# Start-up order, per-batch expert choice, deeper early gather prefetch, and second-group routing moved one trip earlier in the decoder/MoE kernel

A Trainium2 kernel in raw Bass, reviewed for correctness before it was run.

## The reference

~~~python
import numpy as np
import jax
import jax.numpy as jnp
def _softmax(x, axis=-1):
    return jax.nn.softmax(x, axis=axis)
def _gelu(x):
    return jax.nn.gelu(x, approximate=True)
def _silu(x):
    return jax.nn.silu(x)
def _sigmoid(x):
    return jax.nn.sigmoid(x)
def _layernorm(x, axis=-1, eps=1e-05):
    m = jnp.mean(x, axis=axis, keepdims=True)
    v = jnp.var(x, axis=axis, keepdims=True)
    return (x - m) / jnp.sqrt(v + eps)
def _scatter_add(tgt, idx, src, axis=0):
    return tgt.at[idx].add(src)
def _segment_sum(src, seg, n):
    return jax.ops.segment_sum(src, seg, n)
kernel_name = 'mk_decoder_preln_d1_seqx_r4_b50ccf'
def setup_inputs(seed: int=0):
    np.random.seed(seed)
    _w = jnp.asarray
    def _rec_inputs():
        import jax
        import jax.numpy as jnp
        _rk = jax.random.key(seed)
        x = 0.0003765 + 1 * jax.random.normal(jax.random.fold_in(_rk, 1), (8, 256, 256), jnp.float32)
        _lenS = 256 - jax.random.randint(jax.random.fold_in(_rk, 7), (8,), 0, max(1, 256 // 4) + 1, jnp.int32)
        _lenS2 = 256 - jax.random.randint(jax.random.fold_in(_rk, 8), (8,), 0, max(1, 256 // 4) + 1, jnp.int32)
        _ctx_1024P = jax.random.normal(jax.random.fold_in(_rk, 11), (8, 16, 256), jnp.float32)
        _ctx_1024c = jax.random.dirichlet(jax.random.fold_in(_rk, 511), 0.3 * jnp.ones((16,), jnp.float32), (8, 256))
        _ctx_1024t = jnp.einsum('bsk,bkd->bsd', _ctx_1024c, _ctx_1024P)
        _ctx_1024t = _ctx_1024t * jax.lax.rsqrt(jnp.mean(jnp.square(_ctx_1024t)) + 1e-12) * 0.953939
        ctx_1024 = -0.000292821 + 1.00034 * (_ctx_1024t + 0.3 * jax.random.normal(jax.random.fold_in(_rk, 611), (8, 256, 256), jnp.float32))
        _validS = jnp.arange(256)[None, :] < _lenS[:, None]
        _validS2 = jnp.arange(256)[None, :] < _lenS2[:, None]
        _causal = jnp.tril(jnp.ones((256, 256), dtype=bool))
        mask_1x1xSxS2_ik0 = jnp.where(jnp.broadcast_to(_validS2[0:1, None, None, :], (1, 1, 256, 256)), 0, 1).astype(jnp.int32)
        return (x, ctx_1024, mask_1x1xSxS2_ik0)
    x, ctx_1024, mask_1x1xSxS2_ik0 = _rec_inputs()
    def _L0_attn_setup():
        import jax, jax.numpy as jnp
        import numpy as np
        B, S, D = (4, 512, 256)
        GAMMA = 1.0
        key = jax.random.key(seed)
        ks = jax.random.split(key, 9)
        scale = 1.0 / np.sqrt(D)
        return {'x': jax.random.normal(ks[0], (B, S, D), dtype=jnp.float32), 'Wq': jax.random.normal(ks[1], (D, D), dtype=jnp.float32) * scale, 'bq': jax.random.normal(ks[2], (D,), dtype=jnp.float32) * 0.01, 'Wk': jax.random.normal(ks[3], (D, D), dtype=jnp.float32) * scale, 'bk': jax.random.normal(ks[4], (D,), dtype=jnp.float32) * 0.01, 'Wv': jax.random.normal(ks[5], (D, D), dtype=jnp.float32) * scale, 'bv': jax.random.normal(ks[6], (D,), dtype=jnp.float32) * 0.01, 'Wo': jax.random.normal(ks[7], (D, D), dtype=jnp.float32) * scale, 'bo': jax.random.normal(ks[8], (D,), dtype=jnp.float32) * 0.01}
    _L0_attn_all = _L0_attn_setup()
    _L0_attn_in = {k: v for k, v in _L0_attn_all.items() if k in ('Wq', 'bq', 'Wk', 'bk', 'Wv', 'bv', 'Wo', 'bo')}
    del _L0_attn_all
    def _L0_xattn_setup():
        import jax, jax.numpy as jnp
        import numpy as np
        HEADS = 16
        key = jax.random.key(seed)
        ks = jax.random.split(key, 8)
        N, S, E = (2, 512, 256)
        scale = 1.0 / np.sqrt(E)
        inp = {'values': jax.random.normal(ks[0], (N, S, E), jnp.float32), 'keys': jax.random.normal(ks[1], (N, S, E), jnp.float32), 'query': jax.random.normal(ks[2], (N, S, E), jnp.float32), 'mask': jnp.tril(jnp.ones((1, 1, S, S), jnp.int32)), 'Wv': jax.random.normal(ks[3], (E, E), jnp.float32) * scale, 'bv': jnp.zeros((E,), jnp.float32), 'Wk': jax.random.normal(ks[4], (E, E), jnp.float32) * scale, 'bk': jnp.zeros((E,), jnp.float32), 'Wq': jax.random.normal(ks[5], (E, E), jnp.float32) * scale, 'bq': jnp.zeros((E,), jnp.float32), 'Wo': jax.random.normal(ks[6], (E, E), jnp.float32) * scale, 'bo': jnp.zeros((E,), jnp.float32)}
        return inp
    _L0_xattn_all = _L0_xattn_setup()
    _L0_xattn_in = {k: v for k, v in _L0_xattn_all.items() if k in ('Wv', 'bv', 'Wk', 'bk', 'Wq', 'bq', 'Wo', 'bo')}
    del _L0_xattn_all
    def _L0_ffn_setup():
        import jax, jax.numpy as jnp
        import numpy as np
        D_MODEL, D_FF, N_EXPERTS, TOP_K = (256, 1024, 8, 2)
        key = jax.random.key(seed)
        k0, k1, k2, k3 = jax.random.split(key, 4)
        x = jax.random.normal(k0, (2, 512, D_MODEL), dtype=jnp.float32)
        Wg = jax.random.normal(k1, (D_MODEL, N_EXPERTS), dtype=jnp.float32) * 0.02
        W1 = jax.random.normal(k2, (N_EXPERTS, D_MODEL, D_FF), dtype=jnp.float32) * 0.02
        b1 = jnp.zeros((N_EXPERTS, D_FF), dtype=jnp.float32)
        W2 = jax.random.normal(k3, (N_EXPERTS, D_FF, D_MODEL), dtype=jnp.float32) * 0.02
        b2 = jnp.zeros((N_EXPERTS, D_MODEL), dtype=jnp.float32)
        return {'x': x, 'Wg': Wg, 'W1': W1, 'b1': b1, 'W2': W2, 'b2': b2}
    _L0_ffn_all = _L0_ffn_setup()
    _L0_ffn_in = {k: v for k, v in _L0_ffn_all.items() if k in ('Wg', 'W1', 'b1', 'W2', 'b2')}
    del _L0_ffn_all
    return {'x': x, 'ctx_1024': ctx_1024, 'mask_1x1xSxS2_ik0': mask_1x1xSxS2_ik0, 'L0_attn_Wq': _L0_attn_in['Wq'], 'L0_attn_bq': _L0_attn_in['bq'], 'L0_attn_Wk': _L0_attn_in['Wk'], 'L0_attn_bk': _L0_attn_in['bk'], 'L0_attn_Wv': _L0_attn_in['Wv'], 'L0_attn_bv': _L0_attn_in['bv'], 'L0_attn_Wo': _L0_attn_in['Wo'], 'L0_attn_bo': _L0_attn_in['bo'], 'L0_xattn_Wv': _L0_xattn_in['Wv'], 'L0_xattn_bv': _L0_xattn_in['bv'], 'L0_xattn_Wk': _L0_xattn_in['Wk'], 'L0_xattn_bk': _L0_xattn_in['bk'], 'L0_xattn_Wq': _L0_xattn_in['Wq'], 'L0_xattn_bq': _L0_xattn_in['bq'], 'L0_xattn_Wo': _L0_xattn_in['Wo'], 'L0_xattn_bo': _L0_xattn_in['bo'], 'L0_ffn_Wg': _L0_ffn_in['Wg'], 'L0_ffn_W1': _L0_ffn_in['W1'], 'L0_ffn_b1': _L0_ffn_in['b1'], 'L0_ffn_W2': _L0_ffn_in['W2'], 'L0_ffn_b2': _L0_ffn_in['b2']}
def reference(x, ctx_1024, mask_1x1xSxS2_ik0, L0_attn_Wq, L0_attn_bq, L0_attn_Wk, L0_attn_bk, L0_attn_Wv, L0_attn_bv, L0_attn_Wo, L0_attn_bo, L0_xattn_Wv, L0_xattn_bv, L0_xattn_Wk, L0_xattn_bk, L0_xattn_Wq, L0_xattn_bq, L0_xattn_Wo, L0_xattn_bo, L0_ffn_Wg, L0_ffn_W1, L0_ffn_b1, L0_ffn_W2, L0_ffn_b2):
    import jax
    import jax.numpy as jnp
    def _L0_attn_ref(x, Wq, bq, Wk, bk, Wv, bv, Wo, bo):
        import jax, jax.numpy as jnp
        import numpy as np
        B, S, D = (4, 512, 256)
        GAMMA = 1.0
        q = x @ Wq + bq
        k = x @ Wk + bk
        v = x @ Wv + bv
        q_sq = jnp.sum(q * q, axis=-1)
        k_sq = jnp.sum(k * k, axis=-1)
        qk = jnp.einsum('bqd,bkd->bqk', q, k)
        dist_sq = q_sq[:, :, None] + k_sq[:, None, :] - 2.0 * qk
        scores = jnp.exp(-GAMMA * dist_sq)
        attn = jax.nn.softmax(scores, axis=-1)
        out = jnp.einsum('bqk,bkd->bqd', attn, v)
        return out @ Wo + bo
    def _L0_xattn_ref(values, keys, query, mask, Wv, bv, Wk, bk, Wq, bq, Wo, bo):
        import jax, jax.numpy as jnp
        import numpy as np
        HEADS = 16
        N, Lq, E = query.shape
        H = HEADS
        D = E // H
        v = (values @ Wv + bv).reshape(N, -1, H, D)
        k = (keys @ Wk + bk).reshape(N, -1, H, D)
        q = (query @ Wq + bq).reshape(N, Lq, H, D)
        energy = jnp.einsum('nqhd,nkhd->nhqk', q, k)
        neg = jnp.finfo(energy.dtype).min
        energy = jnp.where(mask == 0, neg, energy)
        attn = jax.nn.softmax(energy / jnp.sqrt(jnp.asarray(D, energy.dtype)), axis=-1)
        out = jnp.einsum('nhqk,nkhd->nqhd', attn, v).reshape(N, Lq, E)
        return out @ Wo + bo
    def _L0_ffn_ref(x, Wg, W1, b1, W2, b2):
        import jax, jax.numpy as jnp
        import numpy as np
        D_MODEL, D_FF, N_EXPERTS, TOP_K = (256, 1024, 8, 2)
        B = x.shape[:-1]
        xs = x.reshape(-1, x.shape[-1])
        T = xs.shape[0]
        gate_logits = xs @ Wg
        weights, sel = jax.lax.top_k(gate_logits, TOP_K)
        weights = jax.nn.softmax(weights.astype(jnp.float32), axis=1).astype(x.dtype)
        h = jax.nn.relu(jnp.einsum('td,edf->etf', xs, W1) + b1[:, None, :])
        out_e = jnp.einsum('etf,efd->etd', h, W2) + b2[:, None, :]
        tok = jnp.arange(T)
        picked = out_e[sel, tok[:, None]]
        out = jnp.einsum('tk,tkd->td', weights, picked)
        return out.reshape(*B, x.shape[-1])
    x = x + _L0_attn_ref(_layernorm(x, axis=-1), L0_attn_Wq, L0_attn_bq, L0_attn_Wk, L0_attn_bk, L0_attn_Wv, L0_attn_bv, L0_attn_Wo, L0_attn_bo)
    x = x + _L0_xattn_ref(ctx_1024, ctx_1024, _layernorm(x, axis=-1), mask_1x1xSxS2_ik0, L0_xattn_Wv, L0_xattn_bv, L0_xattn_Wk, L0_xattn_bk, L0_xattn_Wq, L0_xattn_bq, L0_xattn_Wo, L0_xattn_bo)
    x = x + _L0_ffn_ref(_layernorm(x, axis=-1), L0_ffn_Wg, L0_ffn_W1, L0_ffn_b1, L0_ffn_W2, L0_ffn_b2)
    return x
_drawn_inputs = setup_inputs
def setup_inputs(seed=0):
    import zlib
    import numpy as np
    out = dict(_drawn_inputs(seed))
    spreads = {'L0_xattn_bv': (0.0, 0.1),
     'L0_xattn_bk': (0.0, 0.8),
     'L0_xattn_bq': (0.0, 0.269),
     'L0_xattn_bo': (0.0, 0.1),
     'L0_ffn_b1': (0.0, 0.293),
     'L0_ffn_b2': (0.0, 0.1)}
    factors = {'L0_attn_bv': 4.309, 'L0_attn_bo': 4.773}
    for name, (base, spread) in spreads.items():
        noise = np.random.default_rng([zlib.crc32(name.encode()), seed]).standard_normal(out[name].shape)
        drawn = base * np.exp(spread * noise) if base else spread * noise
        out[name] = jnp.asarray(drawn.astype(out[name].dtype))
    for name, factor in factors.items():
        out[name] = (out[name] * factor).astype(out[name].dtype)
    return out
~~~

## The kernel before

This version passed the check below.

Parts that the change does not touch are left out, as marked.

~~~python
from contextlib import ExitStack
from functools import partial
import concourse.bass as bass
from concourse import mybir
F32 = mybir.dt.float32
F32R = mybir.dt.float32r
BF16 = mybir.dt.bfloat16
I32 = mybir.dt.int32
U32 = mybir.dt.uint32
ALU = mybir.AluOpType
ACT = mybir.ActivationFunctionType
AX = mybir.AxisListType
P = 128
NB = 8
S = 256
D = 256
KT = D // P
H = 16
HD = D // H
NE = 8
FF = 1024
FT = FF // P
TT = NB * S // P
EPS = 1e-5
MASKED = -(2.0 ** 120)
WEIGHTS = [(m, n) for m in ("attn", "xattn") for n in ("Wq", "Wk", "Wv", "Wo")]
SPLIT_WEIGHTS = [w for w in WEIGHTS if w not in (("attn", "Wv"), ("attn", "Wo"))]
MOE_LAG = 4
PLACE = KT * FF + FT * D
EARLY = 1
QROWS = 2 * 3 * HD
VCOLS = D + 2
MAX_TILES = (2 * NB * S + NE * (P - 1)) // P
TA = 10
FIRST = -((NE * (P - 1) - 2 * TA * P) // P)
LAST = MAX_TILES + 1 - FIRST
PARTS = (slice(0, TA), slice(TA, TT))
LOCAL = (TA, TT)
COLS = tuple(NE * n for n in LOCAL)
UNROLLED = 18
class Step:
    def __init__(self, j, u):
        self.j, self.u = j, u
        self.v = 2 * j + u
# ... lines 45 to 50 left out
LAST_BATCH = Step((NB - 1) // 2, (NB - 1) % 2)
def pipeline(eng, count, lag, body, first):
    for n in range(first):
        body(Step(n // 2, n % 2))
# ... lines 55 to 58 left out
    for n in range(first + 2 * pairs, count + lag):
        body(Step(n // 2, n % 2))
def wait_count(eng, sem, count, apart):
    if apart is not None and not isinstance(count, int):
        register, passed = apart
        eng.reg_mov(register, count)
        count = eng.snap(register)
        eng.wait_ge(passed, 16)
    eng.wait_ge(sem, count)
class Event:
    def __init__(self, sem, per=1, unit=1):
        self.sem, self.per, self.unit = sem, per, unit
    def at(self, inst):
        inst.then_inc(self.sem, self.unit)
    def wait(self, eng, step, k=None, apart=None):
        if isinstance(step.v, int) and step.v < 0:
            return
        n = self.per if k is None else k + 1
        wait_count(eng, self.sem, step.j * (2 * self.per * self.unit) + (step.u * self.per + n) * self.unit, apart)
class ParityDma:
    def __init__(self, sems, per=1):
        self.sems, self.per = sems, per
    def at(self, inst, step):
        inst.then_inc(self.sems[step.p], 16)
    def wait(self, eng, step, apart=None):
        if isinstance(step.v, int) and step.v < 0:
            return
        wait_count(eng, self.sems[step.p], step.j * (16 * self.per) + 16 * self.per, apart)
def build(nc, inputs, out):
    with ExitStack() as ctx:
        run(Core(nc, inputs, out, ctx))
class Core:
    def __init__(self, nc, t, out, ctx):
        self.nc, self.t, self.out, self.ctx = nc, t, out, ctx
        self.e, self.m, self.hi, self.lo = {}, {}, {}, {}
        self.linked = 0
        self.xn_dram = nc.dram_tensor("xn_rows", (NB * S, D), F32).ap()
        self.out_rows = out.rearrange("b s d -> (b s) d")
def sem(core, name):
    return core.ctx.enter_context(core.nc.semaphore(name))
def event(core, name, per=1):
# ... lines 100 to 102 left out
def run(core):
    nc, t = core.nc, core.t
    core.psum = [core.ctx.enter_context(nc.psum_tensor(f"bank{i}", [P, 512], F32)) for i in range(8)]
# ... lines 106 to 233 left out
def plan_late_experts(core, late_end):
    sb = partial(buffer, core)
    core.hid_t = [sb(f"hid_t{i}", [FT, P]) for i in range(2)]
    core.y = [sb(f"y{i}", [D]) for i in range(2)]
    start = core.cursor
    row_hot, tile_vals = sb("row_hot", [count(1), P], F32R), sb("tile_vals", [count(1), 3, *col_shape(1)], F32R)
    end, core.cursor = core.cursor, start
    core.filler = sb("filler", [2, NE // 2, P])
    assert core.cursor <= end
    core.cursor = start + KT * S * 4
    assert core.cursor == late_end
    core.b1_rows = sb("b1_rows", [P])
    core.cursor = end
    core.b1_cols = sb("b1_cols", [NE * FT])
    core.b2_row = sb("b2_row", [NE * D])
    core.slots_in = [sb(f"slots_in{i}", [D]) for i in range(2)]
    core.slots_t = [sb(f"slots_t{i}", [KT, P]) for i in range(2)]
    core.b1_tile = [sb(f"b1_tile{i}", [FT]) for i in range(2)]
    core.gather_now = [sb(f"gather_now{i}", [1], U32) for i in range(2)]
    core.scatter_now = [sb(f"scatter_now{i}", [1], U32) for i in range(2)]
    core.iota_f = sb("iota_f", [P])
    core.iota_p = sb("iota_p", [TT], I32)
    core.token_f = sb("token_f", [TT])
    core.strict = sb("strict", [P])
    core.choice = sb("choice", [TT, 2])
    core.onehot = sb("onehot", [2, TT, NE])
    core.both = sb("both", [TT, NE])
    start = core.cursor
    core.totals = sb("totals", [TT, NE])
    core.within = sb("within", [TT, NE])
    core.running = [sb(f"running{i}", [TT, NE]) for i in range(2)]
# ... lines 265 to 316 left out
def make_events(core):
    ev = partial(event, core)
    dma = partial(dma_event, core)
    E = core.E = {}
# ... lines 321 to 328 left out
    core.xn_stored = dma("xn_stored")
    per = dict(
        ln0_stats=4, ln0_eps=1, ln0_rstd=1, ln0=2, ln1_stats=4, ln1_eps=1, ln1_rstd=1, ln1=2,
        ln2_stats=4, ln2_eps=1, ln2_rstd=1, ln2=2,
        xb=1, resid1=1,
        p_xnT=1, p_q=1, p_k=1, p_v=1, p_ksq=1, p_s1=1, p_o=2, p_xcT=1, p_cq=1,
        p_ctxT=1, p_ck=1, p_cv=1, p_max=1, p_headsT=2, p_hT=1, p_y2=1, p_xfT=1, p_gate=1,
        s_tile=16, t_tile=16, av=4,
        xnT_hi=1, xnT_lo=1, q_hi=2, k_hi=2, q_square=2, q_norm=1, k_square=2,
        q_split=2, k_split=2, v_hi=1, v_split=1, ksq=1, e1=2, e2=1, p_hi=1, p_split=1, den=2, x1=2,
        xcT_hi=1, xcT_lo=1, cq_hi=2, cq_split=2, ctxT_hi=1, ctxT_lo=1, ck_hi=2, ck_split=2,
        cv=2, maxed=16, m_hi=1, m_lo=1, exp=16, av_out=2, r_heads=2, headsN=2, hT_hi=1, hT_lo=1,
        x2=1, xfT=1, gate=1,
    )
    for n, k in per.items():
        core.e[n] = ev("e_" + n, k)
    core.r = {n: sem(core, "r_" + n) for n in
              "best vec pool both filler filled prefix counted delta ex slots table tabled idx b1_in b1_t".split()}
    core.rows_in, core.rows_out = dma_event(core, "rows_in"), dma_event(core, "rows_out")
    per = dict(gnow=1, snow=1, xT=1, slots_t=1, w1=1, hid=2, act_a=4, act_v=4, b1t=1,
               out=1, y=2)
    for n, k in per.items():
        core.m[n] = ev("m_" + n, k)
def loads(core, eng, dst, src, sem):
    eng.dma_start(dst, src).then_inc(sem, 16)
def x2_of(core, b):
    return core.x2[:, bass.ds(b.v * KT, KT), :]
def setup_sync(core, e):
    t, E = core.t, core.E
    x_rows = t["x"].rearrange("b (t p) d -> p (b t) d", p=P)
    for b in range(2):
        loads(core, e, core.x2[:, b * KT:(b + 1) * KT, :], x_rows[:, b * KT:(b + 1) * KT, :], E[f"x_first{b}"])
    for i, (m, n) in enumerate(WEIGHTS):
        loads(core, e, raw_weight(core, i), t[f"L0_{m}_{n}"].rearrange("(k p) n -> p k n", p=P),
                   E[("weights", "weights_value", "weights_cross", "weights_last")[i // 2]])
def setup_constants(core, e):
    t, sem = core.t, core.E["consts_in"]
    for key in (("attn", "bv"), ("xattn", "bk"), ("xattn", "bq")):
        bias_columns(core, e, key, sem)
    for (m, n), dst in core.bias_row.items():
        row = t[f"L0_{m}_{n}"].rearrange("(a n) -> a n", a=1)
        loads(core, e, dst[:, :], row.partition_broadcast(P), sem)
    loads(core, e, core.gate_w[:, :, :], t["L0_ffn_Wg"].rearrange("(k p) n -> p k n", p=P), sem)
def bias_columns(core, e, key, sem):
    (m, n), dst = key, core.bias_col[key]
    with core.nc.allow_non_contiguous_dma("256 bias values, one per partition"):
# ... lines 375 to 401 left out
def setup_gpsimd(core, e):
    E, pool = core.E, core.E["const_pool"]
    e.memset(core.ident[:, :], 0.0).then_inc(pool, 1)
    e.wait_ge(pool, 1)
    e.affine_select(out=core.ident[:, :], in_=core.ident[:, :], compare_op=ALU.not_equal, fill=1.0,
                    base=0, pattern=[[-1, P]], channel_multiplier=1).then_inc(pool, 1)
    e.memset(core.ones[:, :], 1.0).then_inc(pool, 1)
    e.memset(core.neg_half[:, :], -0.5).then_inc(pool, 1)
    e.memset(core.minus_half[:, :], -0.5).then_inc(pool, 1)
    e.wait_ge(pool, 2)
    e.tensor_copy(core.ident_bf[:, :], core.ident[:, :]).then_inc(pool, 1)
    for i in range(2):
        e.memset(core.v_aug[i][:, :, :, :], 0.0).then_inc(pool, 1)
    e.wait_ge(pool, 8)
    for i in range(2):
        e.memset(core.v_aug[i][:, :, :, HD:HD + 1], 1.0).then_inc(pool, 1)
    for part, value in ((core.hi["v"], 1.0), (core.lo["v"], 0.0)):
        e.memset(part[:, :, D:].bitcast(F32), value).then_inc(E["value_ones"], 1)
    e.wait_ge(pool, 3)
    e.tensor_copy(core.one_rows[:, :], core.ones[0:1, 0:1].to_broadcast([1, S])).then_inc(pool, 1)
    e.wait_ge(pool, 11)
def setup_stacks(core, e):
    E = core.E
# ... lines 425 to 432 left out
def setup_vector(core, e):
    E = core.E
# ... lines 435 to 437 left out
def setup_tensor(core, e):
    E = core.E
# ... lines 440 to 445 left out
    mm.then_inc(E["neg_mask"], 1)
def split_weights(core, name, e, first, count, loads_sem, loads_count):
    E, pieces = core.E, weight_pieces(core)
    if name == "scalar":
# ... lines 450 to 459 left out
def setup_over(core, e):
    E = core.E
# ... lines 462 to 464 left out
def combine_values(core, name, e, part):
    E = core.E
# ... lines 467 to 499 left out
    elif name == "vector":
        if part == 1:
# ... lines 502 to 505 left out
            for m in range(KT):
                e.tensor_scalar(core.value_bias[:, m, :], core.ones[:, :], core.bias_col["attn", "bv"][:, m:m + 1],
                                None, ALU.mult).then_inc(E["value_bias"], 1)
        elif part == 2:
            e.wait_ge(E["bias_product"], 1)
            row = core.bias_row["attn", "bo"]
            e.tensor_tensor(row[:, :], core.psum[4][:, 0:D], row[:, :], ALU.add).then_inc(E["output_bias"], 1)
def first_iteration(core, name, eng, it):
    def at(lag, fn, *args):
        fn(core, name, eng, it.back(lag), it, *args)
    at(-1, st_moments, 0)
    if name == "gpsimd":
        setup_stacks(core, eng)
    if name != "gpsimd":
        at(-1, st_normalise, 0)
    split_weights(core, name, eng, 0, 2, "weights", 16 * 2)
    at(-1, st_transpose, "xnT")
    combine_values(core, name, eng, 0)
    split_weights(core, name, eng, 2, 4, "weights_cross", 16 * 2)
    if name == "scalar":
        eng.wait_ge(core.E["consts_first"], 16 * 4)
    at(-1, st_project, "k")
    at(-1, st_project, "q")
    combine_values(core, name, eng, 1)
    at(-1, st_key_norms)
    at(-1, st_rbf)
    combine_values(core, name, eng, 2)
    at(-1, st_value)
    split_weights(core, name, eng, 6, 2, "weights_last", 16 * 2)
    if name == "gpsimd":
        at(-1, st_normalise, 0)
def attention(core, name, eng, it):
    def at(lag, fn, *args):
        b = it.back(lag)
        if b.inside(NB):
            fn(core, name, eng, b, it, *args)
    def scores(lag, *tiles):
        for n in tiles:
            at(lag, st_scores, n)
    def exps(lag, *tiles):
        for n in tiles:
            at(lag, st_exps, n)
# ... lines 548 to 568 left out
    choosing, placing = it.v == NB, it.v == NB + 1
    if it.v == -1:
        first_iteration(core, name, eng, it)
        return
    if it.v > 0:
        at(0, st_rbf)
    elif name in ("tensor", "scalar"):
        setup_over(core, eng)
    at(-1, st_moments, 0)
    scores(1, 3)
    at(3, st_output)
    exps(2, 0, 1)
    at(0, st_rbf_split)
    at(3, st_moments, 2)
    if choosing and name == "gpsimd":
        routing_gpsimd(core, eng)
    if choosing and name == "vector":
        memory_over(core, eng)
        routing_choice(core, eng, 0)
    if placing and name == "vector":
        routing_table(core, eng, 0, 1)
    at(0, st_transpose, "ctxT")
    exps(2, 2, 3, 4)
    at(0, st_rbf_out)
    exps(2, 5, 6)
    if placing and name == "tensor":
        table_product(core, eng, 0, 0)
    at(2, st_weighted, 0)
    exps(2, 7)
    at(0, st_moments, 1)
    exps(2, 8, 9)
    at(0, st_normalise, 1)
    exps(2, 10)
    if choosing and name == "tensor":
        prefix_product(core, eng, 0)
    if placing and name == "tensor":
        table_product(core, eng, 0, 1)
    if it.v == 0 and name == "tensor":
        eng.wait_ge(core.E["const_vec"], len(weight_pieces(core)))
    at(0, st_project, "ck")
    exps(2, 11)
    at(0, st_transpose, "xcT")
    at(2, st_weighted, 1)
    exps(2, 12)
    if placing and name == "tensor":
        table_product(core, eng, 0, 2)
    at(-1, st_normalise, 0)
# ... lines 616 to 638 left out
    at(-1, st_value)
    at(-1, st_key_norms)
    at(2, st_weighted, 3)
    scores(1, 12, 13)
    at(3, st_router_transpose)
    at(2, st_heads_transposed)
    scores(1, 14, 15)
    at(3, st_router)
    at(0, st_cross_value)
    at(1, st_maxima)
    at(2, st_transpose, "hT")
    scores(0, 0, 1, 2)
    if choosing and name == "vector":
        routing_slots(core, eng, 0)
        routing_table(core, eng, 0, 0)
def bank_free(eng, b, *readers):
    for event, back, k in readers:
        if b.back(back).inside(NB):
            event.wait(eng, b.back(back), k)
            return
def st_moments(core, name, eng, b, it, n):
    stats, eps_done, rstd_done, done = (core.e[f"ln{n}{x}"] for x in ("_stats", "_eps", "_rstd", ""))
    if name == "vector":
        src = core.x1[:, :, :] if n == 1 else x2_of(core, b)
        if n == 0:
            if isinstance(b.v, int) and b.v < 2:
                eng.wait_ge(core.E[f"x_first{b.v}"], 16)
            else:
                eng.wait_ge(core.E["x_rest"], 16)
        elif n == 1:
            core.e["x1"].wait(eng, b, apart=core.apart)
        else:
            core.e["x2"].wait(eng, b, apart=core.apart)
        for t in range(KT):
            stats.at(eng.bn_stats(core.stats[:, n, t, :], src[:, t, :]))
        for t in range(KT):
            stats.wait(eng, b, t, apart=core.apart)
            stats.at(eng.bn_aggr(core.moments[:, n, t, :], core.stats[:, n, t, :]))
    elif name == "gpsimd":
        stats.wait(eng, b, apart=core.apart)
        eps_done.at(eng.tensor_scalar(core.rstd[:, n, :], core.moments[:, n, :, 1], EPS, None, ALU.add))
        eps_done.wait(eng, b)
        rstd_done.at(eng.tensor_tensor(core.rstd[:, n, :], core.rstd[:, n, :], core.minus_half[:, :], ALU.pow))
def st_normalise(core, name, eng, b, it, n):
# ... lines 683 to 703 left out
    elif name == "sync" and n == 0:
        core.e["p_ctxT"].wait(eng, b.back(1), apart=core.apart)
        rows = core.t["ctx_1024"].rearrange("b (t p) d -> b p t d", p=P)
        core.ctx_loaded.at(eng.dma_start(core.ctx_in[:, :, :], rows[b.v]), b)
    elif name == "sync" and n == 2:
        store_normalised(core, eng, b)
def store_normalised(core, eng, b):
    core.e["ln2"].wait(eng, b, apart=core.apart)
    rows = core.xn_dram.rearrange("(b t p) d -> b p t d", p=P, t=KT)
    core.xn_stored.at(eng.dma_start(rows[b.v], core.xn_ffn[:, :, :]), b)
# ... lines 714 to 769 left out
def st_project(core, name, eng, b, it, which):
# ... lines 771 to 826 left out
    elif name == "sync" and which in ("ck", "cq"):
        split.wait(eng, b, apart=core.apart)
        core.e["t_tile"].wait(eng, b.back(2), apart=core.apart)
        if which == "cq" and isinstance(b.v, int) and b.v < 2:
            eng.wait_ge(core.E["stacks_zero"], b.v + 1)
# ... lines 832 to 876 left out
def st_rbf(core, name, eng, b, it):
# ... lines 878 to 891 left out
    elif name == "scalar":
# ... lines 893 to 903 left out
        core.e["p_hi"].at(eng.activation(core.hi["p"][:, :, :], core.prob[:, :, :], ACT.Copy))
def st_rbf_split(core, name, eng, b, it):
    if name == "vector":
        core.e["p_hi"].wait(eng, b)
# ... lines 908 to 1059 left out
def st_heads_transposed(core, name, eng, b, it):
    for qt in range(KT):
        ps = core.psum[qt]
        if name == "tensor":
            if qt == 0:
                bank_free(eng, b, (core.e["q_split"], -3, 1), (core.e["ck_split"], -2, 1), (core.e["m_lo"], 0, 0))
                if b.v == NB - 2:
                    eng.wait_ge(core.r["counted"], 1)
                elif b.v == NB - 1:
                    eng.wait_ge(core.r["tabled"], 1)
            else:
                bank_free(eng, b, (core.e["ksq"], -3, 0), (core.e["cq_split"], -2, 1), (core.e["x2"], 1, 0))
# ... lines 1072 to 1106 left out
def store_residual(core, eng, b):
    core.e["x2"].wait(eng, b)
    loads(core, eng, core.out.rearrange("b (t p) d -> b p t d", p=P)[b.v], x2_of(core, b), core.E["residual_out"])
def st_router_transpose(core, name, eng, b, it):
# ... lines 1111 to 1123 left out
def st_router(core, name, eng, b, it):
    ps = core.psum[2]
    if name == "tensor":
        core.e["xfT"].wait(eng, b)
        for t in range(KT):
            for c in range(KT):
# ... lines 1130 to 1136 left out
def memory_over(core, eng):
    core.e["p_cv"].wait(eng, LAST_BATCH)
    core.e["cv"].wait(eng, LAST_BATCH)
    core.e["resid1"].wait(eng, LAST_BATCH)
def experts_sync(core, e):
    t, r = core.t, core.r
    core.e["av"].wait(e, LAST_BATCH.back(1), 3)
    load_expert(core, e, EARLY, core.E["experts_in"])
    memory_over(core, e)
    for x in range(NE):
        rows = t["L0_ffn_b1"][NE - 1 - x].rearrange("(f p) -> f p", p=P)
        e.dma_start(core.b1_rows[x * FT:(x + 1) * FT, :], rows).then_inc(r["b1_in"], 16)
    for x in range(NE):
        row = t["L0_ffn_b2"][NE - 1 - x:NE - x, :]
        loads(core, e, core.b2_row[:, x * D:(x + 1) * D], row.partition_broadcast(P), core.E["experts_b"])
def experts_rest_sync(core, e):
    for x in range(EARLY + 1, NE):
        if x == EARLY + 2:
            core.e["p_hT"].wait(e, LAST_BATCH)
        load_expert(core, e, x, core.E["experts_in"])
def load_expert(core, eng, x, sem):
    if x > 0:
        eng.wait_ge(sem, 32 * x)
    place = core.experts_w[:, (NE - 1 - x) * PLACE:(NE - x) * PLACE]
    for n, part in (("W1", place[:, 0:KT * FF]), ("W2", place[:, KT * FF:])):
# ... lines 1162 to 1164 left out
def routing_gpsimd(core, e):
    pool = core.r["pool"]
    memory_over(core, e)
    e.iota(core.iota_i[:, :], pattern=[[1, P]], base=0, channel_multiplier=0).then_inc(pool, 1)
    e.wait_ge(pool, 1)
    e.tensor_copy(core.iota_f[:, :], core.iota_i[:, :]).then_inc(pool, 1)
    e.affine_select(out=core.strict[:, :], in_=core.ones[:, :], compare_op=ALU.is_gt, fill=0.0, base=0,
                    pattern=[[1, P]], channel_multiplier=-1).then_inc(pool, 1)
    e.iota(core.iota_p[:, :], pattern=[[P, TT]], base=1, channel_multiplier=1).then_inc(pool, 1)
    e.wait_ge(pool, 4)
    e.tensor_copy(core.token_f[:, :], core.iota_p[:, :]).then_inc(pool, 1)
    e.memset(core.table[1][:, :, :], 0.0).then_inc(pool, 1)
    e.memset(core.total_count[:, :], 0.0).then_inc(pool, 1)
def routing_exp(core, e, g):
    part = PARTS[g]
    e.wait_ge(core.r["delta"], g + 1)
    e.activation(core.ex[:, part], core.delta[:, part], ACT.Exp).then_inc(core.r["ex"], 1)
def prefix_banks(core, g):
    ps = core.psum[(0, 7)[g]]
    n = (PARTS[g].stop - PARTS[g].start) * NE
    return ps[:, 0:n], ps[:, 2 * P:2 * P + n]
def prefix_product(core, e, g):
    r = core.r
    within, totals = prefix_banks(core, g)
    e.wait_ge(r["pool"], 3)
    e.wait_ge(r["both"], g + 1)
    flat = core.both[:, PARTS[g], :].rearrange("p t e -> p (t e)")
    e.matmul(within, core.strict[:, :], flat, start=True, stop=True)
    e.matmul(totals, core.ones[:, :], flat, start=True, stop=True).then_inc(r["prefix"], 1)
def table_product(core, e, g, c):
    r, buf = core.r, c % 2 if g == 0 else 0
    if g == 1 and c == 0:
        e.wait_ge(r["counted"], 2)
    e.wait_ge(r["slots"], 4 * g + c + 1)
    for tt in range(count(g)):
        mm = e.matmul(core.psum[(0, 7)[g]][:, 0:3 * COLS[g]], core.row_hot[g][buf][:, tt, :],
                      core.tile_vals[g][buf][:, tt, :, :, :].rearrange("p a e t -> p (a e t)"),
                      start=c == 0 and tt == 0, stop=c == 3 and tt == count(g) - 1)
    mm.then_inc(r["table"], 1)
def b1_transpose(core, e):
    r, n = core.r, NE * FT
    e.wait_ge(r["b1_in"], 16 * NE)
    e.transpose(core.psum[0][:, 2 * P:2 * P + n], core.b1_rows[0:n, :], core.ident[0:n, 0:n]).then_inc(r["b1_t"], 1)
def link(core, inst):
    inst.then_inc(core.r["vec"], 1)
    core.linked += 1
def settle(core, e):
    e.wait_ge(core.r["vec"], core.linked)
def bc(ap, shape, dim):
    return ap.unsqueeze(dim).to_broadcast(shape)
def best_experts(core, e, g):
    best, first, last = core.r["best"], PARTS[g].start, PARTS[g].stop
    for tt in range(first, last):
        e.max(core.top8[:, tt, :], core.logits[:, tt, :]).then_inc(best, 1)
    for tt in range(first, last):
        e.wait_ge(best, first + tt + 1)
        e.max_index(core.idx8[:, tt, :], core.top8[:, tt, :], core.logits[:, tt, :]).then_inc(best, 1)
    e.wait_ge(best, 2 * last)
def routing_choice(core, e, g):
    r, part = core.r, PARTS[g]
    n = part.stop - part.start
    core.e["gate"].wait(e, Step(*divmod(part.stop // KT - 1, 2)))
    best_experts(core, e, g)
    e.tensor_tensor(core.delta[:, part], core.top8[:, part, 1], core.top8[:, part, 0], ALU.subtract)\
        .then_inc(r["delta"], 1)
    link(core, e.tensor_copy(core.choice[:, part, :], core.idx8[:, part, 0:2]))
    settle(core, e)
    if g == 0:
        e.wait_ge(r["pool"], 2)
    for j in range(2):
        link(core, e.tensor_tensor(core.onehot[:, j, part, :], bc(core.iota_f[:, 0:NE], [P, n, NE], 1),
                                   bc(core.choice[:, part, j], [P, n, NE], 2), ALU.is_equal))
    settle(core, e)
    e.tensor_tensor(core.both[:, part, :], core.onehot[:, 0, part, :], core.onehot[:, 1, part, :], ALU.add)\
        .then_inc(r["both"], 1)
def running_sum(core, e, buffers, n):
    src, dst = buffers
# ... lines 1242 to 1249 left out
def routing_counts(core, e, g):
    r, part = core.r, PARTS[g]
    n = part.stop - part.start
    within, totals = (ap.rearrange("p (t e) -> p t e", e=NE) for ap in prefix_banks(core, g))
    e.wait_ge(r["prefix"], g + 1)
    link(core, e.tensor_copy(core.totals[:, 0:n, :], totals))
    link(core, e.tensor_copy(core.running[0][:, 0:n, :], totals))
    e.tensor_copy(core.within[:, 0:n, :], within).then_inc(r["counted"], 1)
    settle(core, e)
    e.wait_ge(r["counted"], g + 1)
    if g == 1:
        link(core, e.tensor_tensor(core.running[0][:, 0, :], core.totals[:, 0, :], core.first_count[:, :], ALU.add))
# ... lines 1262 to 1287 left out
def filler_hot(core, e, half):
    n, experts = NE // 2, slice(half * NE // 2, (half + 1) * NE // 2)
    if half == 1:
        e.wait_ge(core.r["filled"], 1)
    e.tensor_tensor(core.filler[:, :, :, :], bc(bc(core.iota_f[:, :], [P, n, P], 1), [P, 2, n, P], 1),
                    bc(core.filler_row[:, :, experts], [P, 2, n, P], 3), ALU.is_equal).then_inc(core.r["filler"], 1)
def filler_product(core, e, half):
    e.wait_ge(core.r["counted"], 2)
    e.wait_ge(core.r["filler"], half + 1)
    for x in range(NE // 2):
        col = 3 * P + half * NE // 2 + x
        for tt in range(2):
            mm = e.matmul(core.psum[7][:, col:col + 1], core.filler[:, tt, x, :], core.token_f[:, tt:tt + 1],
                          start=tt == 0, stop=tt == 1)
    mm.then_inc(core.r["filled"], 1)
def filler_columns(core, e):
    e.wait_ge(core.r["filled"], 2)
    link(core, e.tensor_copy(core.first_ids[:, :], core.psum[7][:, 3 * P:3 * P + NE]))
    link(core, e.tensor_copy(core.spare[:, COLS[1]:], core.token_f[:, 0:1]))
# ... lines 1307 to 1332 left out
def tile_numbers(core, e, ends, n):
# ... lines 1334 to 1342 left out
    settle(core, e)
def tile_tables(core, e, first, n):
    link(core, e.tensor_scalar(core.loads_f[:, 0:n], core.expert_f[:, 0:n], float(NE - EARLY), -32.0,
                               ALU.min, ALU.mult))
# ... lines 1347 to 1352 left out
def routing_slots(core, e, g):
    r, part = core.r, PARTS[g]
    n = part.stop - part.start
    e.wait_ge(r["ex"], g + 1)
    link(core, e.tensor_scalar(core.one_plus[:, part], core.ex[:, part], 1.0, None, ALU.add))
    for j in range(2):
# ... lines 1359 to 1377 left out
    if g == 0:
        e.wait_ge(r["pool"], 7)
def routing_table(core, e, g, c):
    r, j, n, width = core.r, c // 2, count(g), LOCAL[g]
    first = PARTS[g].start + c % 2 * n
# ... lines 1383 to 1385 left out
    if c >= 1:
        e.wait_ge(r["slots"], 4 * g + c)
    if c >= 2 and g == 0:
        e.wait_ge(r["table"], c - 1)
    if c >= 1 and g == 1:
        e.wait_ge(r["table"], 4 + c)
    link(core, e.tensor_tensor(hot[:, :, :], bc(core.iota_f[:, 0:width], [P, n, width], 1),
                               bc(core.slot_tile[:, j, tiles], [P, n, width], 2), ALU.is_equal))
# ... lines 1394 to 1400 left out
    for a in range(3):
        last = e.tensor_tensor(tile_vals[:, :, a, :, :], bc(core.onehot[:, j, tiles, :], [P, n, NE, width], 3),
                               bc(vals[:, a, :, :], [P, n, NE, width], 2), ALU.mult)
    last.then_inc(r["slots"], 1)
def routing_index(core, e, g):
    r, n = core.r, COLS[g] + g
    ids, tmp = core.table[g][:, 0, 0:n], core.tmp
    e.wait_ge(r["table"], 4 * (g + 1))
    if g == 0:
        e.wait_ge(r["b1_t"], 1)
    ps = core.psum[(0, 7)[g]][:, 0:3 * COLS[g]].rearrange("p (a c) -> p a c", a=3)
    link(core, e.tensor_copy(core.table[g][:, :, 0:COLS[g]], ps))
    if g == 0:
        link(core, e.tensor_copy(core.b1_cols[:, :], core.psum[0][:, 2 * P:2 * P + NE * FT]))
        settle(core, e)
        e.tensor_tensor(core.slot_weight[g][:, :], core.table[g][:, 1, :], core.table[g][:, 2, :], ALU.add)\
            .then_inc(r["tabled"], 1)
    else:
        settle(core, e)
# ... lines 1420 to 1439 left out
    settle(core, e)
    e.tensor_copy(core.jump[:, :], core.taken[:, :]).then_inc(r["idx"], 1)
def experts(core, name, eng, it):
    n = it.v if isinstance(it.v, int) else None
    def at(lag, fn):
        b = it.back(lag)
        if b.inside(MAX_TILES):
            fn(core, name, eng, b)
    if name == "gpsimd":
        if n == 0:
            eng.wait_ge(core.r["idx"], 1)
            for b in (3, 4):
                core.xn_stored.wait(eng, Step(b // 2, b % 2))
        if n == FIRST:
            eng.wait_ge(core.r["idx"], 2)
            for b in (6, 7):
                core.xn_stored.wait(eng, Step(b // 2, b % 2))
        at(0, ex_gather)
        if n == 1:
            st_moments(core, name, eng, LAST_BATCH, it, 2)
        at(4, ex_scatter)
    elif name == "tensor":
        if n == 1:
            st_output(core, name, eng, LAST_BATCH, it)
        at(1, ex_rows_t)
        at(2, ex_hidden)
        if n == 2:
            st_router_transpose(core, name, eng, LAST_BATCH, it)
        if n == 5:
            prefix_product(core, eng, 1)
        elif n in (7, 8):
            filler_product(core, eng, n - 7)
        if n in (9, 10, 11, 12):
            table_product(core, eng, 1, n - 9)
        at(3, ex_out)
        if n == 3:
            st_router(core, name, eng, LAST_BATCH, it)
    elif name == "scalar":
        at(1, ex_rows_t)
        at(2, ex_hidden)
        if n == 2:
            store_residual(core, eng, LAST_BATCH)
            store_normalised(core, eng, LAST_BATCH)
            st_router_transpose(core, name, eng, LAST_BATCH, it)
        if n == 5:
            routing_exp(core, eng, 1)
    elif name == "vector":
        if n != 2:
            at(1, ex_weights)
        if n == 1:
            st_output(core, name, eng, LAST_BATCH, it)
            st_moments(core, name, eng, LAST_BATCH, it, 2)
            ex_weights(core, name, eng, Step(0, 1))
            st_normalise(core, name, eng, LAST_BATCH, it, 2)
        at(2, ex_hidden)
        if n == 12:
            routing_index(core, eng, 1)
        at(3, ex_out)
        if n == 3:
            st_router(core, name, eng, LAST_BATCH, it)
            routing_choice(core, eng, 1)
        elif n == 5:
            routing_counts(core, eng, 1)
            filler_rows(core, eng)
        elif n == 6:
            filler_hot(core, eng, 0)
            last_tiles(core, eng)
        elif n == 7:
            filler_hot(core, eng, 1)
            routing_slots(core, eng, 1)
        elif n in (8, 9, 10, 11):
            if n == 8:
                filler_columns(core, eng)
            routing_table(core, eng, 1, n - 8)
def expert_of(core, eng, b):
    return eng.value_load(core.tile_expert[0:1, bass.ds(b.v, 1)], min_val=0, max_val=NE - 1)
def column_of(core, eng, b):
    g = 0 if isinstance(b.v, int) and b.v < FIRST else 1
    return g, eng.value_load(core.tile_col[0:1, bass.ds(b.v, 1)], min_val=0, max_val=COLS[g] + g - 1)
def ex_gather(core, name, eng, b):
    core.rows_in.wait(eng, b.back(2), apart=core.apart)
    g, col = column_of(core, eng, b)
    core.m["gnow"].at(eng.tensor_copy(core.gather_now[b.p][:, :], core.gather_idx[g][:, bass.ds(col, 1)]))
    core.m["gnow"].wait(eng, b, apart=core.apart)
    core.m["xT"].wait(eng, b.back(2), apart=core.apart)
    core.rows_in.at(eng.indirect_dma_start(
        core.slots_in[b.p][:, :], None, core.xn_dram[0:PARTS[g].stop * P, :],
        bass.IndirectOffsetOnAxis(ap=core.gather_now[b.p][:, :], axis=0)), b)
def ex_scatter(core, name, eng, b):
    core.rows_out.wait(eng, b.back(2), apart=core.apart)
    g, col = column_of(core, eng, b)
    core.m["snow"].at(eng.tensor_copy(core.scatter_now[b.p][:, :], core.scatter_idx[g][:, bass.ds(col, 1)]))
    core.m["snow"].wait(eng, b, apart=core.apart)
    core.m["y"].wait(eng, b, apart=core.apart)
    if isinstance(b.v, int) and b.v == 0:
        eng.wait_ge(core.E["residual_out"], 16 * NB)
    core.rows_out.wait(eng, b.back(1), apart=core.apart)
    core.rows_out.at(eng.indirect_dma_start(
        core.out_rows, bass.IndirectOffsetOnAxis(ap=core.scatter_now[b.p][:, :], axis=0),
        core.y[b.p][:, :], None, compute_op=ALU.add), b)
def ex_rows_t(core, name, eng, b):
    ps = core.psum[0]
    if name == "tensor":
        core.rows_in.wait(eng, b)
        core.m["slots_t"].wait(eng, b.back(1))
        for c in range(KT):
            mm = eng.transpose(ps[:, c * P:(c + 1) * P], core.slots_in[b.p][:, c * P:(c + 1) * P],
                               core.ident[:, :])
        core.m["xT"].at(mm)
    elif name == "scalar":
        core.m["xT"].wait(eng, b)
        core.m["hid"].wait(eng, b.back(2))
        core.m["slots_t"].at(eng.activation(core.slots_t[b.p][:, :, :], ps[:, 0:KT * P], ACT.Copy))
def ex_weights(core, name, eng, b):
    if name == "vector":
        x = expert_of(core, eng, b)
        loads_due = eng.value_load(core.tile_loads[0:1, bass.ds(b.v, 1)], min_val=32 * EARLY, max_val=32 * NE)
        eng.wait_ge(core.E["experts_in"], loads_due)
        core.m["hid"].wait(eng, b.back(2))
# ... lines 1559 to 1591 left out
def ex_out(core, name, eng, b):
    ps = core.psum[1 + b.p]
    if name == "tensor":
# ... lines 1595 to 1598 left out
        if isinstance(b.v, int) and b.v == 1:
            core.e["gate"].wait(eng, LAST_BATCH)
        for f in range(FT):
            mm = eng.matmul(ps[:, 0:D], core.hid_t[b.p][:, f, :],
# ... lines 1603 to 1605 left out
    elif name == "vector":
        x = expert_of(core, eng, b)
        core.m["out"].wait(eng, b)
        core.rows_out.wait(eng, b.back(2))
        if isinstance(b.v, int) and b.v == 0:
            eng.wait_ge(core.E["experts_b"], 16 * NE)
            core.xn_stored.wait(eng, LAST_BATCH)
        g, col = column_of(core, eng, b)
        core.m["y"].at(eng.tensor_tensor(core.y[b.p][:, :], ps[:, 0:D], core.b2_row[:, bass.ds(x * D, D)], ALU.add))
# ... lines 1615 to 1623 left out
def finish_sync(core, e):
    for i in (MAX_TILES - 2, MAX_TILES - 1):
        core.rows_out.wait(e, Step(i // 2, i % 2))
def finish_vector(core, e):
    pass
INPUTS = ["x", "ctx_1024", "mask_1x1xSxS2_ik0"] + [
    f"L0_{m}_{n}" for m in ("attn", "xattn") for n in ("Wq", "bq", "Wk", "bk", "Wv", "bv", "Wo", "bo")] + [
    f"L0_ffn_{n}" for n in ("Wg", "W1", "b1", "W2", "b2")]
def kernel(**inputs):
# ... lines 1633 to 1637 left out
    handles = {n: nc.dram_tensor(n, a.shape, mybir.dt.from_np(a.dtype), kind="ExternalInput").ap()
               for n, a in arrays.items()}
    out = nc.dram_tensor("out", (NB, S, D), F32, kind="ExternalOutput").ap()
# ... lines 1641 to 1644 left out
~~~

## The change

The change shortens the kernel's start-up, its hand-over from attention to experts, and the second half of the routing. The first four expert gathers are issued together into four row buffers; the two extra buffers borrow memory that the second routing table needs only later. The top-2 search runs per batch as its logits appear. The second group's prefix, filler and table work moves one expert trip earlier. At the start, the second batch's load, the tensor engine's weight wait and the first probability split are reordered to let the first batch through sooner.

~~~diff
--- before.py
+++ after.py
@@ -83,8 +83,20 @@
     def wait(self, eng, step, apart=None):
         if isinstance(step.v, int) and step.v < 0:
             return
         wait_count(eng, self.sems[step.p], step.j * (16 * self.per) + 16 * self.per, apart)
+class RowsIn:
+    def __init__(self, sems):
+        self.sems = sems
+    def at(self, inst, step):
+        early = isinstance(step.v, int) and 2 <= step.v < 4
+        inst.then_inc(self.sems[step.v if early else step.p], 16)
+    def wait(self, eng, step, apart=None):
+        if isinstance(step.v, int) and step.v < 4:
+            if step.v >= 0:
+                eng.wait_ge(self.sems[step.v], 16)
+            return
+        wait_count(eng, self.sems[step.p], step.j * 16, apart)
 def build(nc, inputs, out):
     with ExitStack() as ctx:
         run(Core(nc, inputs, out, ctx))
 class Core:
@@ -242,15 +254,18 @@
     assert core.cursor <= end
     core.cursor = start + KT * S * 4
     assert core.cursor == late_end
     core.b1_rows = sb("b1_rows", [P])
+    more = [sb(f"slots_in{i}", [D]) for i in range(2, 4)]
+    more_now = [sb(f"gather_now{i}", [1], U32) for i in range(2, 4)]
+    assert core.cursor <= end
     core.cursor = end
     core.b1_cols = sb("b1_cols", [NE * FT])
     core.b2_row = sb("b2_row", [NE * D])
-    core.slots_in = [sb(f"slots_in{i}", [D]) for i in range(2)]
+    core.slots_in = [sb(f"slots_in{i}", [D]) for i in range(2)] + more
     core.slots_t = [sb(f"slots_t{i}", [KT, P]) for i in range(2)]
     core.b1_tile = [sb(f"b1_tile{i}", [FT]) for i in range(2)]
-    core.gather_now = [sb(f"gather_now{i}", [1], U32) for i in range(2)]
+    core.gather_now = [sb(f"gather_now{i}", [1], U32) for i in range(2)] + more_now
     core.scatter_now = [sb(f"scatter_now{i}", [1], U32) for i in range(2)]
     core.iota_f = sb("iota_f", [P])
     core.iota_p = sb("iota_p", [TT], I32)
     core.token_f = sb("token_f", [TT])
@@ -337,15 +352,16 @@
         xnT_hi=1, xnT_lo=1, q_hi=2, k_hi=2, q_square=2, q_norm=1, k_square=2,
         q_split=2, k_split=2, v_hi=1, v_split=1, ksq=1, e1=2, e2=1, p_hi=1, p_split=1, den=2, x1=2,
         xcT_hi=1, xcT_lo=1, cq_hi=2, cq_split=2, ctxT_hi=1, ctxT_lo=1, ck_hi=2, ck_split=2,
         cv=2, maxed=16, m_hi=1, m_lo=1, exp=16, av_out=2, r_heads=2, headsN=2, hT_hi=1, hT_lo=1,
-        x2=1, xfT=1, gate=1,
+        x2=1, xfT=1, gate=1, best=4,
     )
     for n, k in per.items():
         core.e[n] = ev("e_" + n, k)
     core.r = {n: sem(core, "r_" + n) for n in
-              "best vec pool both filler filled prefix counted delta ex slots table tabled idx b1_in b1_t".split()}
-    core.rows_in, core.rows_out = dma_event(core, "rows_in"), dma_event(core, "rows_out")
+              "vec pool both filler filled prefix counted delta ex slots table tabled idx b1_in b1_t".split()}
+    core.rows_in = RowsIn([sem(core, f"rows_in{i}") for i in range(4)])
+    core.rows_out = dma_event(core, "rows_out")
     per = dict(gnow=1, snow=1, xT=1, slots_t=1, w1=1, hid=2, act_a=4, act_v=4, b1t=1,
                out=1, y=2)
     for n, k in per.items():
         core.m[n] = ev("m_" + n, k)
@@ -355,11 +371,12 @@
     return core.x2[:, bass.ds(b.v * KT, KT), :]
 def setup_sync(core, e):
     t, E = core.t, core.E
     x_rows = t["x"].rearrange("b (t p) d -> p (b t) d", p=P)
-    for b in range(2):
-        loads(core, e, core.x2[:, b * KT:(b + 1) * KT, :], x_rows[:, b * KT:(b + 1) * KT, :], E[f"x_first{b}"])
+    loads(core, e, core.x2[:, 0:KT, :], x_rows[:, 0:KT, :], E["x_first0"])
     for i, (m, n) in enumerate(WEIGHTS):
+        if i == 2:
+            loads(core, e, core.x2[:, KT:2 * KT, :], x_rows[:, KT:2 * KT, :], E["x_first1"])
         loads(core, e, raw_weight(core, i), t[f"L0_{m}_{n}"].rearrange("(k p) n -> p k n", p=P),
                    E[("weights", "weights_value", "weights_cross", "weights_last")[i // 2]])
 def setup_constants(core, e):
     t, sem = core.t, core.E["consts_in"]
@@ -517,19 +534,23 @@
     if name == "gpsimd":
         setup_stacks(core, eng)
     if name != "gpsimd":
         at(-1, st_normalise, 0)
-    split_weights(core, name, eng, 0, 2, "weights", 16 * 2)
+    if name != "tensor":
+        split_weights(core, name, eng, 0, 2, "weights", 16 * 2)
     at(-1, st_transpose, "xnT")
     combine_values(core, name, eng, 0)
+    if name == "tensor":
+        split_weights(core, name, eng, 0, 2, "weights", 16 * 2)
     split_weights(core, name, eng, 2, 4, "weights_cross", 16 * 2)
     if name == "scalar":
         eng.wait_ge(core.E["consts_first"], 16 * 4)
     at(-1, st_project, "k")
     at(-1, st_project, "q")
     combine_values(core, name, eng, 1)
     at(-1, st_key_norms)
     at(-1, st_rbf)
+    at(-1, st_rbf_split)
     combine_values(core, name, eng, 2)
     at(-1, st_value)
     split_weights(core, name, eng, 6, 2, "weights_last", 16 * 2)
     if name == "gpsimd":
@@ -577,9 +598,10 @@
     at(-1, st_moments, 0)
     scores(1, 3)
     at(3, st_output)
     exps(2, 0, 1)
-    at(0, st_rbf_split)
+    if it.v > 0:
+        at(0, st_rbf_split)
     at(3, st_moments, 2)
     if choosing and name == "gpsimd":
         routing_gpsimd(core, eng)
     if choosing and name == "vector":
@@ -590,18 +612,18 @@
     at(0, st_transpose, "ctxT")
     exps(2, 2, 3, 4)
     at(0, st_rbf_out)
     exps(2, 5, 6)
+    if choosing and name == "tensor":
+        prefix_product(core, eng, 0)
     if placing and name == "tensor":
         table_product(core, eng, 0, 0)
     at(2, st_weighted, 0)
     exps(2, 7)
     at(0, st_moments, 1)
     exps(2, 8, 9)
     at(0, st_normalise, 1)
     exps(2, 10)
-    if choosing and name == "tensor":
-        prefix_product(core, eng, 0)
     if placing and name == "tensor":
         table_product(core, eng, 0, 1)
     if it.v == 0 and name == "tensor":
         eng.wait_ge(core.E["const_vec"], len(weight_pieces(core)))
@@ -647,8 +669,9 @@
     at(0, st_cross_value)
     at(1, st_maxima)
     at(2, st_transpose, "hT")
     scores(0, 0, 1, 2)
+    at(3, st_best)
     if choosing and name == "vector":
         routing_slots(core, eng, 0)
         routing_table(core, eng, 0, 0)
 def bank_free(eng, b, *readers):
@@ -1211,21 +1234,21 @@
 def settle(core, e):
     e.wait_ge(core.r["vec"], core.linked)
 def bc(ap, shape, dim):
     return ap.unsqueeze(dim).to_broadcast(shape)
-def best_experts(core, e, g):
-    best, first, last = core.r["best"], PARTS[g].start, PARTS[g].stop
-    for tt in range(first, last):
-        e.max(core.top8[:, tt, :], core.logits[:, tt, :]).then_inc(best, 1)
-    for tt in range(first, last):
-        e.wait_ge(best, first + tt + 1)
-        e.max_index(core.idx8[:, tt, :], core.top8[:, tt, :], core.logits[:, tt, :]).then_inc(best, 1)
-    e.wait_ge(best, 2 * last)
+def st_best(core, name, eng, b, it):
+    if name == "vector":
+        best, tiles = core.e["best"], range(b.v * KT, (b.v + 1) * KT)
+        core.e["gate"].wait(eng, b)
+        for tt in tiles:
+            best.at(eng.max(core.top8[:, tt, :], core.logits[:, tt, :]))
+        for t, tt in enumerate(tiles):
+            best.wait(eng, b, t)
+            best.at(eng.max_index(core.idx8[:, tt, :], core.top8[:, tt, :], core.logits[:, tt, :]))
 def routing_choice(core, e, g):
     r, part = core.r, PARTS[g]
     n = part.stop - part.start
-    core.e["gate"].wait(e, Step(*divmod(part.stop // KT - 1, 2)))
-    best_experts(core, e, g)
+    core.e["best"].wait(e, Step(*divmod(part.stop // KT - 1, 2)))
     e.tensor_tensor(core.delta[:, part], core.top8[:, part, 1], core.top8[:, part, 0], ALU.subtract)\
         .then_inc(r["delta"], 1)
     link(core, e.tensor_copy(core.choice[:, part, :], core.idx8[:, part, 0:2]))
     settle(core, e)
@@ -1453,9 +1476,15 @@
         if n == FIRST:
             eng.wait_ge(core.r["idx"], 2)
             for b in (6, 7):
                 core.xn_stored.wait(eng, Step(b // 2, b % 2))
-        at(0, ex_gather)
+        if n == 0:
+            for b in range(4):
+                ex_gather(core, name, eng, Step(b // 2, b % 2))
+        elif n in (2, 3):
+            at(-2, ex_gather)
+        elif n is None or n >= 6:
+            at(0, ex_gather)
         if n == 1:
             st_moments(core, name, eng, LAST_BATCH, it, 2)
         at(4, ex_scatter)
     elif name == "tensor":
@@ -1464,15 +1493,15 @@
         at(1, ex_rows_t)
         at(2, ex_hidden)
         if n == 2:
             st_router_transpose(core, name, eng, LAST_BATCH, it)
-        if n == 5:
+        if n == 4:
             prefix_product(core, eng, 1)
-        elif n in (7, 8):
-            filler_product(core, eng, n - 7)
-        if n in (9, 10, 11, 12):
-            table_product(core, eng, 1, n - 9)
+        elif n in (6, 7):
+            filler_product(core, eng, n - 6)
         at(3, ex_out)
+        if n in (8, 9, 10, 11):
+            table_product(core, eng, 1, n - 8)
         if n == 3:
             st_router(core, name, eng, LAST_BATCH, it)
     elif name == "scalar":
         at(1, ex_rows_t)
@@ -1480,9 +1509,9 @@
         if n == 2:
             store_residual(core, eng, LAST_BATCH)
             store_normalised(core, eng, LAST_BATCH)
             st_router_transpose(core, name, eng, LAST_BATCH, it)
-        if n == 5:
+        if n == 4:
             routing_exp(core, eng, 1)
     elif name == "vector":
         if n != 2:
             at(1, ex_weights)
@@ -1496,36 +1525,42 @@
             routing_index(core, eng, 1)
         at(3, ex_out)
         if n == 3:
             st_router(core, name, eng, LAST_BATCH, it)
+            st_best(core, name, eng, LAST_BATCH, it)
             routing_choice(core, eng, 1)
-        elif n == 5:
+        elif n == 4:
             routing_counts(core, eng, 1)
             filler_rows(core, eng)
-        elif n == 6:
+        elif n == 5:
             filler_hot(core, eng, 0)
             last_tiles(core, eng)
-        elif n == 7:
+        elif n == 6:
             filler_hot(core, eng, 1)
             routing_slots(core, eng, 1)
-        elif n in (8, 9, 10, 11):
-            if n == 8:
+        elif n in (7, 8, 9, 10):
+            if n == 7:
                 filler_columns(core, eng)
-            routing_table(core, eng, 1, n - 8)
+            routing_table(core, eng, 1, n - 7)
 def expert_of(core, eng, b):
     return eng.value_load(core.tile_expert[0:1, bass.ds(b.v, 1)], min_val=0, max_val=NE - 1)
 def column_of(core, eng, b):
     g = 0 if isinstance(b.v, int) and b.v < FIRST else 1
     return g, eng.value_load(core.tile_col[0:1, bass.ds(b.v, 1)], min_val=0, max_val=COLS[g] + g - 1)
+def gather_buffers(core, b):
+    n = b.v if isinstance(b.v, int) and 2 <= b.v < 4 else b.p
+    return core.slots_in[n], core.gather_now[n]
 def ex_gather(core, name, eng, b):
-    core.rows_in.wait(eng, b.back(2), apart=core.apart)
+    rows, now = gather_buffers(core, b)
+    before = b.back(4 if isinstance(b.v, int) and b.v < 6 else 2)
+    core.rows_in.wait(eng, before, apart=core.apart)
     g, col = column_of(core, eng, b)
-    core.m["gnow"].at(eng.tensor_copy(core.gather_now[b.p][:, :], core.gather_idx[g][:, bass.ds(col, 1)]))
+    core.m["gnow"].at(eng.tensor_copy(now[:, :], core.gather_idx[g][:, bass.ds(col, 1)]))
     core.m["gnow"].wait(eng, b, apart=core.apart)
-    core.m["xT"].wait(eng, b.back(2), apart=core.apart)
+    core.m["xT"].wait(eng, before, apart=core.apart)
     core.rows_in.at(eng.indirect_dma_start(
-        core.slots_in[b.p][:, :], None, core.xn_dram[0:PARTS[g].stop * P, :],
-        bass.IndirectOffsetOnAxis(ap=core.gather_now[b.p][:, :], axis=0)), b)
+        rows[:, :], None, core.xn_dram[0:PARTS[g].stop * P, :],
+        bass.IndirectOffsetOnAxis(ap=now[:, :], axis=0)), b)
 def ex_scatter(core, name, eng, b):
     core.rows_out.wait(eng, b.back(2), apart=core.apart)
     g, col = column_of(core, eng, b)
     core.m["snow"].at(eng.tensor_copy(core.scatter_now[b.p][:, :], core.scatter_idx[g][:, bass.ds(col, 1)]))
@@ -1542,9 +1577,9 @@
     if name == "tensor":
         core.rows_in.wait(eng, b)
         core.m["slots_t"].wait(eng, b.back(1))
         for c in range(KT):
-            mm = eng.transpose(ps[:, c * P:(c + 1) * P], core.slots_in[b.p][:, c * P:(c + 1) * P],
+            mm = eng.transpose(ps[:, c * P:(c + 1) * P], gather_buffers(core, b)[0][:, c * P:(c + 1) * P],
                                core.ident[:, :])
         core.m["xT"].at(mm)
     elif name == "scalar":
         core.m["xT"].wait(eng, b)
~~~

## The check

The check is the build for the chip, then a run in the instruction-level simulator with its race detector on. The run must end, and the outputs must be finite and agree with the reference within bounds. The ways it can end:

A. it passes
B. a data race: two accesses to the same memory (SBUF, PSUM or DRAM) that nothing orders, a PSUM bank conflict among them
C. a semaphore race: a wait that different increments can meet, or an increment or clear that is not ordered with a wait and can change what the wait sees
D. deadlock or hang: instructions wait on each other for ever, whether the build finds the cycle, the simulator stops, or the run times out
E. NaN or inf turns up in an output or on the way
F. wrong values: finite, but they differ from the reference by more than the check allows
G. a read of memory that was never written or still holds another tile's data, or an access out of bounds
H. the build refuses the kernel: no space, an operand or instruction that the hardware rules do not allow, or a check of the builder such as low-precision accumulation
I. the chip stops the program with an error

## The review, before the run

**Gather counts.** `RowsIn` puts steps 2 and 3 on semaphores 2 and 3, and every other step on its parity. Semaphore 0 counts steps 0, 4, 6, …, so step 4 waits `step.j * 16` = 32, step 6 waits 48 and step 18 waits 144. Step 18 is the ninth increment on that semaphore, and 9·16 = 144. Semaphore 1 works the same way. Each later gather first waits for the previous gather on its semaphore and for that step's `xT`, so no wait can be met by a later DMA.

**Gather order.** Trip 0 issues 0–3, trip 2 issues 4, trip 3 issues 5, and trips from 6 on issue their own. `gnow` therefore still counts v+1. Steps 4 and 5 use `back(4)`, which names the true previous owner of `slots_in[0]` and `slots_in[1]`. Step 6 uses `back(2)`, which is step 4. All of 0–3 read group 0 rows, covered by the `xn_stored` waits for batches 3 and 4.

**Borrowed memory.** Relative to `start`:
- `row_hot` is 0–1536 and `tile_vals` 1536–6144, taking `count(1)` as 3.
- `filler` is 0–4096 and `b1_rows` 2048–2560.
- The new rows are 2560–4608, followed by two index words.

The assertion against `end` holds. Trip 0 gathers follow `idx`, which follows `b1_t`, `b1_in` and `memory_over`, so the region's attention use has ended.

The last read is the transpose of step 3, on PE trip 4. `filler_hot(0)` now writes on vector trip 5, after `core.m["out"].wait(eng, b)` for step 2. On PE that product follows the hidden product of step 3, which needs `slots_t(3)` and so `xT(3)`. `tile_vals` follows on trip 7. Both are ordered.

**Second-group routing.**
- `both` (vector 3) feeds the prefix (PE 4), then the counts (vector 4).
- `filler_hot` on vector 5 and 6 feeds `filler_product` on PE 6 and 7, then `filler_columns` on vector 7.
- `routing_table` on vector 7–10 feeds `table_product` on PE 8–11, then `routing_index` on vector 12.
- `routing_table(1,1)` on vector 8 waits for table 5 from PE 8. That PE work needs only vector trip 7 and the ordinary expert events, so there is no cycle.
- `routing_exp` on scalar 4 needs only `delta` from vector 3.

Bank 7 is protected by `counted`, `filled` and `slots`. The Trainium skill's page "PSUM — Partial Sum Buffer" says a first matmul clears written bits across the whole bank, on the 32-partition quadrants it writes. The filler sums are finished and read before table 0 starts, so that is harmless.

**First prefix moved earlier on PE.** It writes bank 0 in trip 8 before weighted and exp work. `table_product(0, 0)` already uses that bank at the same point of trip 9, across the same lag-2 operations. The operations crossed contain no lag-1 scores. Vector reaches `both` without anything PE issues after the prefix.

**Per-batch choice.** Four increments per batch give 4v+t+1 inside and 20 or 32 for the two `routing_choice` waits. Batches 0–4 are searched by trip 7, before trip 8 chooses. `gate` orders the logits. Results go to separate columns, so the arithmetic is unchanged.

**Start-up.** `x_first1` keeps its own semaphore. The PE weight wait still precedes `st_project`, and transposes do not need the split weights. `st_rbf_split` for batch 0 runs once, after `st_rbf`, and is skipped in trip 0. Its vector wait on `p_hi` depends on scalar and PE work already issued.

**Least trust.** `core.top8` and `core.idx8` are now written from trip 3, before `memory_over`. Their allocation is in omitted lines. If they shared attention memory, this would be a race. They are absent from the visible late list just before `choice`, where they would naturally stand, which suggests they sit with the persistent `logits`. Next is `lo["p"]`, written earlier while raw weights 6 and 7 are unread. Eight raw weights fill exactly one expert `PLACE` (4096 floats), which suggests a separate region. The omitted tensor part of `split_weights` is third.

Chances: A 0.75, B 0.12, C 0.02, D 0.04, E 0.01, F 0.02, G 0.01, H 0.02, I 0.01.

Forecast: A

## The result

The version passed the check. It also gave the right result on a Trainium2 chip.

## Which parts matter

Each of these was run through the same check:

- the change without its part at lines 1484 to 1546 (from `if n == 5:`) of the kernel before: deadlocked ("DeadlockException: Deadlock detected! / simulate(): machine quiescent with 18 timeline(s) still parked — deadlock: /   core 0 I-2448: parked on SemWait { wait: SyncWait { sync_type: semaphore, id: 243, ant_name: Some("m_b1t"), wait_mode: sem_ge_imm, wait_value: Some(3), wait_reg: None }, receive_overhead_ns: 4 }")

## Why

**The last batch's expert choice.** `routing_choice` now waits `core.e["best"]` instead of searching by itself. The event has four increments per batch. The wait for group 1 names batch 7, `Step(3, 1)`, so its value is 3·8 + 4 + 4 = 32.

In `attention`, `at(3, st_best)` reaches batch 6 in trip 9, which makes 28. Batch 7 is finished in `experts`, so the last four must come from `st_best(core, name, eng, LAST_BATCH, it)`, placed in vector trip 3 between `st_router` and `routing_choice(core, eng, 1)`.

**The run with a part left out.** The part from line 1484 to 1546 holds that call, the moved scalar and vector trips, and the new buffers in `ex_gather` and in the transpose. Without it the simulator stopped with a timeline parked on `m_b1t` at 3. With one increment per step, 3 is step 2.

By reading, vector code order in trip 3 is `ex_weights(2)`, `ex_hidden(1)`, `ex_out(0)`, `st_router`, `routing_choice`. `ex_hidden(2)` comes after these, in trip 4. With `st_best` missing, `routing_choice` waits for 32 while only 28 can arrive, and vector never reaches trip 4. If `b1t` for step 2 is raised there, the parked timeline waits for vector, and vector waits for an increment that no instruction makes.

The lines that raise `b1t` are left out. The message names only one of 18 parked timelines, so this is the best-fitting account rather than a proven one.

**Trips moved on all engines together.** The left-out part also returns vector's moved routing steps to their old, one trip later places, while the tensor engine keeps its earlier trips. In tensor trip 6, `filler_product` comes before `ex_out(3)`. In the old vector trip 6, `ex_out(3)` comes before `filler_hot(core, eng, 0)`.

The tensor engine would then wait on `filler` for vector, and vector would wait on `out` for the tensor engine. That is a second deadlock, found by reading. A stop at step 2 suggests that it was not reached first; it was not run alone.

In the passing version, vector trip 5 raises `filler` after `ex_out(2)`, whose product ends tensor trip 5. Tensor trip 6 can therefore pass.

**Borrowed rows.** `slots_in2` and `slots_in3` lie 2560 to 4608 bytes past `start`, and `filler` covers 0 to 4096. The first overwrite is `filler_hot(0)` in vector trip 5, after `core.m["out"].wait(eng, b)` for step 2. In tensor order, that product stands after the transpose of step 3 in trip 4. By the waits shown, a fill placed in vector trip 3 would lose that order (not run).

**Gather counts.** Steps 2 and 3 have semaphores of their own, so semaphore 0 counts steps 0, 4, 6 and onward. `step.j * 16` gives 32 at step 4 and 144 at step 18, the second and ninth increments. The old formula would ask for 48 at step 4, where only 32 can come (not run).

Steps 4 and 5 use `back(4)`, the true earlier owners of buffers 0 and 1.

**Not settled.** No run isolates the start-up order, the earlier `st_rbf_split`, the earlier first prefix, or the placement of `top8` and `idx8`. The full version's pass covers them together.

## On a chip

A simulator pass alone does not show real engine and DMA timing, or the PSUM written bits that an earlier kernel left; the Trainium skill's page "PSUM — Partial Sum Buffer" says these persist. The visible accumulation groups begin with `start` set, as in `start=c == 0 and tt == 0`. The result states that this version was also right on a Trainium2 chip, but shows neither a time nor a number of runs.

## The review in hindsight

The forecast was right. The step that carried it was the trip table for the second group's routing. It set each producer one trip ahead of its tensor consumer, for example "`filler_hot` on vector 5 and 6 feeds `filler_product` on PE 6 and 7". The byte offsets for the borrowed rows and the recount of the gather semaphores closed two other new hazards with numbers.

There is one real gap. The review wrote "Four increments per batch give 4v+t+1 inside and 20 or 32 for the two `routing_choice` waits" and then showed only that batches 0 to 4 are searched in time. It never said who supplies the step from 28 to 32. The answer is the separate `st_best(core, name, eng, LAST_BATCH, it)` call in expert trip 3, because `at(3, st_best)` ends with batch 6. The run with a part left out removed this call, along with the other edits in that part, and deadlocked.

The least trust went to `top8` and `idx8`, whose allocation is in omitted lines. Their absence from the visible late list was fair but indirect evidence. The pass bears it out without showing the allocation.

## What to carry to other kernels

When a whole-group step is split into per-batch steps with a counted event, add up every call site, including the last batch that is handled outside the main loop, and compare the sum with the largest wait. When work moves one trip earlier, check its trip on every engine that produces or consumes it, and check whether each wait comes before or after the ordinary per-trip hand-over in code order. Here the change without its scalar, vector and gather part deadlocked, while the whole change passed.
